# A change to a kernel

A Trainium2 kernel in Tile for eight cores. Each change is traced through the code before it is run; then its result is given, and at the end why.

## The inputs

From the reference program:

~~~python
kernel_name = 'mk_recurrent_d1_jaxref_r8_b316b1'
~~~

The reference program's inputs, by name, type and shape, before any split over the cores:

~~~text
L0_attn_u: bfloat16 [4, 256, 256]
L0_attn_W_in: bfloat16 [1156, 256]
L0_attn_W_conv: bfloat16 [640, 1, 4]
L0_attn_b_conv: bfloat16 [640]
L0_attn_dt_bias: bfloat16 [4]
L0_attn_A_log: bfloat16 [4]
L0_attn_D: bfloat16 [4]
L0_attn_norm_w: bfloat16 [512]
L0_attn_W_out: bfloat16 [256, 512]
L0_ffn_wg: bfloat16 [256, 8]
L0_ffn_fc1_w: bfloat16 [8, 256, 1024]
L0_ffn_fc1_b: bfloat16 [8, 1024]
L0_ffn_fc2_w: bfloat16 [8, 1024, 256]
L0_ffn_fc2_b: bfloat16 [8, 256]
~~~

## The kernel

This version passes the check below. Parts that the changes do not touch are left out, as marked.

~~~python
import numpy as np
import ml_dtypes
import concourse.bass as bass
import concourse.tile as tile
from concourse import mybir
BF = mybir.dt.bfloat16
F32 = mybir.dt.float32
ACT = mybir.ActivationFunctionType
ALU = mybir.AluOpType
AX = mybir.AxisListType
ET = mybir.EngineType
GROUPS = [list(range(8))]
def input_shard_spec():
    e8 = ("core_a", "core_b", "hbm")
    return {
        "L0_ffn_fc1_w": (e8, None, None),
        "L0_ffn_fc1_b": (e8, None),
        "L0_ffn_fc2_w": (e8, None, None),
        "L0_ffn_fc2_b": (e8, None),
        "L0_attn_dt_bias": ("hbm",),
        "L0_attn_A_log": ("hbm",),
        "L0_attn_D": ("hbm",),
        "L0_attn_norm_w": ("hbm",),
        "L0_attn_W_out": (None, "hbm"),
    }
def kernel(tc, ins, outs):
    nc = tc.nc
    u = ins["L0_attn_u"][:].flatten_outer_dims()
    w_in, w_conv, b_conv = ins["L0_attn_W_in"], ins["L0_attn_W_conv"], ins["L0_attn_b_conv"]
    out = outs[0]
    pt_d = nc.inline_tensor(np.eye(8, dtype=np.float32), name="ptab")
    V, S, G, T = nc.vector, nc.scalar, nc.gpsimd, nc.tensor
    with tc.sbuf_pool(name="sb", bufs=1) as sb, tc.psum_pool(name="ps", bufs=1) as ps:
        def pst(tag, name, shape=(128, 512), dtype=F32):
            return ps.tile(list(shape), dtype, name=name, tag=tag, bufs={"t": 2, "l": 1, "g": 2, "m": 3}[tag])
        def sbt(name, shape, dtype=BF):
# ... lines 37 to 43 stand in the diff
        winz = sbt("winz", [128, 2, 256])
        wdt = sbt("wdt", [2, 256])
        wcv = sbt("wcv", [128, 5, 4])
        fc1 = sbt("fc1", [128, 2, 1024])
        fc2 = sbt("fc2", [128, 8, 256])
        wout = sbt("wout", [128, 2, 256])
        nwr = sbt("nwr", [2, 128])
        dpar = sbt("dpar", [128, 2])
        alog = sbt("alog", [128, 2])
        dtb = sbt("dtb", [128, 2])
        b1 = sbt("b1", [128, 8])
        b2 = sbt("b2", [1, 256])
        bcv = sbt("bcv", [1, 640])
        ident = sbt("ident", [128, 128])
        ustr = sbt("ustr", [128, 128])
        lstr = sbt("lstr", [128, 128])
        n256 = sbt("n256", [128, 128])
        maskn = sbt("maskn", [128, 384])
        iota = sbt("iota", [128, 256])
        uif = sbt("uif", [128, 128], F32)
        onesf = sbt("onesf", [128, 128], F32)
        zero = sbt("zero", [128, 512])
        ones = sbt("ones", [128, 256])
        mean_w = sbt("mean_w", [128, 128])
        epst = sbt("epst", [128, 1], F32)
        onet = sbt("onet", [128, 1], F32)
        mhalf = sbt("mhalf", [128, 1], F32)
        c01 = sbt("c01", [128, 2], F32)
# ... lines 72 to 78 stand in the diff
        ssend = sbt("ssend", [128, 260])
        srecv = sbt("srecv", [128, 8, 260])
        full = sbt("full", [128, 8, 256])
        def bc128(ap):
            return ap[:].unsqueeze(0).to_broadcast([128, 2])
        with tc.manual_schedule(engines={ET.SP}):
# ... lines 85 to 102 stand in the diff
            sy(out=xo[:], in_=u[bass.ds(pid * 128, 128), :])
        ENG = {ET.PE, ET.Activation, ET.DVE, ET.Pool}
        with tc.manual_schedule(engines=ENG):
            S.preload_act_table_set("natural_log_exp_and_others")
            S.dma_start(out=wg[:], in_=ins["L0_ffn_wg"][:, :].rearrange("(k p) e -> p k e", p=128))
# ... lines 108 to 114 stand in the diff
            V.memset(ones[:], 1.0)
            V.memset(onesf[:], 1.0)
            V.memset(epst[:], 1e-5)
            V.memset(onet[:], 1.0)
            V.memset(mhalf[:], -0.5)
            V.memset(c01[:, 0:1], 0.0)
            V.memset(c01[:, 1:2], 1.0)
# ... lines 122 to 223 stand in the diff
            wdr = sbt("wdr", [128, 2, 2], F32)
            wds = sbt("wds", [128, 2, 2, 2])
            wdmS = sbt("wdmS", [128, 2], F32)
            S.copy(out=wdmS[:], in_=wdm[:])
            G.tensor_tensor(out=wdr[:], in0=wdT[:], in1=wdmS[:].unsqueeze(1).to_broadcast([128, 2, 2]), op=ALU.subtract)
# ... lines 229 to 237 stand in the diff
                e.tensor_scalar(out=P[:, j, :], in0=iota[:], scalar1=posc[:, j:j + 1], scalar2=None, op0=ALU.is_equal)
# ... lines 239 to 293 stand in the diff
            for k in range(2):
# ... lines 295 to 319 stand in the diff
                G.tensor_tensor(out=diag[:, t0 * 4:t1 * 4], in0=ident[:].unsqueeze(1).to_broadcast([128, n, 128]),
# ... lines 321 to 347 stand in the diff
                    for k in range(2):
                        T.matmul(xp[:, i, :], winT[:, k, 256 + t * 128:384 + t * 128], xmT[:, k, :], start=(k == 0), stop=(k == 1))
                V.tensor_copy(out=xpre[:, ts[0]:ts[0] + len(ts), 4:260], in_=xp[:, 0:len(ts), :])
            xc = sbt("xc", [128, 2, 256])
            bc = sbt("bc", [64, 2, 256])
            th = sbt("th", [128, 4, 256])
            def conv_bc():
                bcp = pst("m", "bcp", (64, 2, 256))
                for i in range(2):
                    for k in range(4):
                        T.matmul(bcp[:, i, :], diag[:, 8 + k, i * 64:(i + 1) * 64], xpre[:, 2, 1 + k:257 + k], start=(k == 0), stop=False)
                    T.matmul(bcp[:, i, :], bcx[:, 256 + i * 64:320 + i * 64], onerow, start=False, stop=True)
                S.activation(out=th[0:64, 2:4, :], in_=bcp[:], func=ACT.Tanh, scale=0.5)
                V.scalar_tensor_tensor(out=bc[:], in0=th[0:64, 2:4, :], scalar=1.0, in1=bcp[:], op0=ALU.add, op1=ALU.mult)
            def conv_x():
                cp = pst("m", "cp", (128, 2, 256))
                for t in range(2):
                    for k in range(4):
                        T.matmul(cp[:, t, :], diag[:, t * 4 + k, :], xpre[:, t, 1 + k:257 + k], start=(k == 0), stop=False)
                    T.matmul(cp[:, t, :], bcx[:, t * 128:(t + 1) * 128], onerow, start=False, stop=True)
                S.activation(out=th[:, 0:2, :], in_=cp[:], func=ACT.Tanh, scale=0.5)
                V.scalar_tensor_tensor(out=xc[:], in0=th[:, 0:2, :], scalar=1.0, in1=cp[:], op0=ALU.add, op1=ALU.mult)
            hT = sbt("hT", [128, 8, 256])
            def ffn1(mm):
                hp = pst("g", f"hp{mm}", (128, 2, 256))
                for i in range(2):
                    m = mm * 2 + i
                    for k in range(2):
                        T.matmul(hp[:, i, :], fc1[:, k, m:1024:8], dT[:, k, :], start=(k == 0), stop=(k == 1))
                for i in range(2):
                    m = mm * 2 + i
# ... lines 379 to 384 stand in the diff
            T.matmul(cc_p[:, 0, :], uif[:], adt[:, 0, :], start=True, stop=True)
            T.matmul(cc_p[:, 1, :], uif[:], adt[:, 1, :], start=True, stop=False)
            T.matmul(cc_p[:, 1, :], onesf[:], adt[:, 0, :], start=False, stop=True)
            cown = sbt("cown", [128, 2, 2], F32)
            csb = sbt("csb", [128, 2, 3, 2])
            cr1 = sbt("cr1", [128, 2, 2], F32)
            bias = sbt("bias", [128, 2, 2], F32)
            V.tensor_copy(out=cown[:], in_=cc_p[:])
            G.tensor_copy(out=csb[:, :, 0, :], in_=cown[:])
            G.tensor_tensor(out=cr1[:], in0=cown[:], in1=csb[:, :, 0, :], op=ALU.subtract)
# ... lines 395 to 412 stand in the diff
            z8 = sbt("z8", [128, 8], F32)
            V.tensor_reduce(out=z8[:], in_=ex[:, :, 0:8], axis=AX.X, op=ALU.add)
# ... lines 415 to 456 stand in the diff
                    j = jj * 2 + i
                    for c in range(2):
                        T.matmul(yp[:, i, :], PT[:, c, j * 128:(j + 1) * 128], eo[:, c, :], start=(c == 0), stop=(c == 1))
                if jj % 2 == 0:
# ... lines 461 to 466 stand in the diff
            cc.wait_inc(recv, n, acquire=[yrecv[:]])
        with tc.manual_schedule(engines=ENG):
            zs = sbt("zs", [128, 2, 256])
            zt = sbt("zt", [128, 2, 256])
            wzp = pst("t", "wzp", (128, 2, 256), BF)
            for k in range(2):
                for t in range(2):
                    T.transpose(wzp[:, k, t * 128:(t + 1) * 128], winz[:, t, k * 128:(k + 1) * 128], ident[:])
            V.tensor_copy(out=winT[:, :, 0:256], in_=wzp[:])
            zp = pst("m", "zp", (128, 2, 256))
            for t in range(2):
                for k in range(2):
                    T.matmul(zp[:, t, :], winT[:, k, t * 128:(t + 1) * 128], xmT[:, k, :], start=(k == 0), stop=(k == 1))
            S.activation(out=zt[:], in_=zp[:], func=ACT.Tanh, scale=0.5)
            V.scalar_tensor_tensor(out=zs[:], in0=zt[:], scalar=1.0, in1=zp[:], op0=ALU.add, op1=ALU.mult)
            g_p = pst("m", "g_p", (128, 384))
            T.matmul(g_p[:, 0:256], bc[:, 0, 0:128], bc[:, 1, :], start=True, stop=True)
            T.matmul(g_p[:, 256:384], bc[:, 0, 128:256], bc[:, 1, 128:256], start=True, stop=True)
            Gm = sbt("Gm", [128, 384])
            V.tensor_scalar(out=Gm[:], in0=g_p[:], scalar1=0.125, scalar2=None, op0=ALU.mult)
            xkp = pst("t", "xkp", (128, 4, 128), BF)
            for j in range(2):
                for h in range(2):
                    T.transpose(xkp[:, j * 2 + h, :], xc[:, h, j * 128:(j + 1) * 128], ident[:])
            xtk = sbt("xtk", [128, 4, 128])
            V.tensor_tensor(out=xtk[:], in0=xkp[:], in1=dt[:].unsqueeze(2).to_broadcast([128, 4, 128]), op=ALU.mult)
            MT = sbt("MT", [128, 2, 384])
            V.tensor_tensor(out=MT[:], in0=E[:], in1=Gm[:].unsqueeze(1).to_broadcast([128, 2, 384]), op=ALU.mult)
            y_p = pst("m", "y_p", (128, 2, 256))
            for h in range(2):
                T.matmul(y_p[:, h, :], dI[:, h, :], xc[:, h, :], start=True, stop=False)
                T.matmul(y_p[:, h, :], xtk[:, h, :], MT[:, h, 0:256], start=False, stop=False)
                T.matmul(y_p[:, h, 128:256], xtk[:, 2 + h, :], MT[:, h, 256:384], start=False, stop=True)
            gT = sbt("gT", [128, 2, 256])
            V.tensor_tensor(out=gT[:], in0=y_p[:], in1=zs[:], op=ALU.mult)
            gsq = sbt("gsq", [128, 2, 256])
            V.tensor_tensor(out=gsq[:], in0=gT[:], in1=gT[:], op=ALU.mult)
            nw_p = pst("t", "nw_p", (128, 2), BF)
            T.transpose(nw_p[:], nwr[:], ident[0:2, 0:2])
            nwc = sbt("nwc", [128, 2], F32)
            V.tensor_copy(out=nwc[:], in_=nw_p[:])
            wop = pst("t", "wop", (128, 2, 256), BF)
            for c in range(2):
                for t in range(2):
                    T.transpose(wop[:, c, t * 128:(t + 1) * 128], wout[:, t, c * 128:(c + 1) * 128], ident[:])
            woT = sbt("woT", [128, 2, 256])
            V.tensor_tensor(out=woT[:], in0=wop[:], in1=nwc[:].unsqueeze(2).to_broadcast([128, 2, 256]), op=ALU.mult)
            ms_p = pst("l", "ms_p", (128, 2))
            s_p = pst("m", "s_p", (128, 2, 256))
            for j in range(2):
                for c in range(2):
                    T.matmul(ms_p[:, j:j + 1], gsq[:, c, j * 128:(j + 1) * 128], ones[:, 0:1], start=(c == 0), stop=(c == 1))
                for c in range(2):
                    T.matmul(s_p[:, j, :], gT[:, c, j * 128:(j + 1) * 128], woT[:, c, :], start=(c == 0), stop=(c == 1))
            S.copy(out=ssend[:, 0:256], in_=s_p[:, bass.ds(1 - apar, 1), :].rearrange("p a f -> p (a f)"))
            moth = sbt("moth", [128, 1], F32)
            S.copy(out=moth[:], in_=ms_p[:, bass.ds(1 - apar, 1)])
            V.tensor_copy(out=ssend[:, 256:257], in_=moth[:])
            V.tensor_tensor(out=ssend[:, 257:258], in0=moth[:], in1=ssend[:, 256:257], op=ALU.subtract)
            smine = sbt("smine", [128, 256], F32)
            mmine = sbt("mmine", [128, 1], F32)
            S.copy(out=smine[:], in_=s_p[:, bass.ds(apar, 1), :].rearrange("p a f -> p (a f)"))
            S.copy(out=mmine[:], in_=ms_p[:, bass.ds(apar, 1)])
            V.memset(ssend[:, 258:260], 0.0)
        with tc.collective(replica_groups=GROUPS, shared_outs=[srecv[:]], sems=1, stream="c") as cc:
            (recv,) = cc.sems
            n = cc.remote_dma_broadcast_einops(srecv[:], ssend[:], remote_sem=recv, repeat="R p f -> S p R f")
            cc.wait_inc(recv, n, acquire=[srecv[:]])
        with tc.manual_schedule(engines=ENG):
            peer = (apid // 2) * 2 + (1 - apar)
            sth = sbt("sth", [128, 260], F32)
            S.copy(out=sth[:], in_=srecv[:, bass.ds(peer, 1), :].rearrange("p a f -> p (a f)"))
            msv = sbt("msv", [128, 1], F32)
            V.tensor_scalar(out=msv[:], in0=sth[:, 256:257], scalar1=mmine[:], scalar2=sth[:, 257:258], op0=ALU.add, op1=ALU.add)
            V.tensor_scalar(out=msv[:], in0=msv[:], scalar1=1.0 / 512.0, scalar2=4e-5, op0=ALU.mult, op1=ALU.add)
            rrs = sbt("rrs", [128, 1], F32)
            G.tensor_tensor(out=rrs[:], in0=msv[:], in1=mhalf[:], op=ALU.pow)
            s_sb = sbt("s_sb", [128, 256], F32)
            V.tensor_tensor(out=s_sb[:], in0=smine[:], in1=sth[:, 0:256], op=ALU.add)
            V.tensor_scalar(out=s_sb[:], in0=s_sb[:], scalar1=rrs[:], scalar2=0.5, op0=ALU.mult, op1=ALU.mult)
            fy = pst("g", "fy", (128, 256))
            for r in range(8):
                T.matmul(fy[:], ident[:], yrecv[:, r, :], start=(r == 0), stop=(r == 7))
            ft = sbt("ft", [128, 256], F32)
            S.activation(out=ft[:], in_=fy[:], func=ACT.Tanh, scale=0.5)
            pr = sbt("pr", [128, 256], F32)
            V.scalar_tensor_tensor(out=pr[:], in0=ft[:], scalar=1.0, in1=fy[:], op0=ALU.add, op1=ALU.mult)
            V.tensor_tensor(out=pr[:], in0=pr[:], in1=s_sb[:], op=ALU.mult)
            fin = sbt("fin", [128, 256])
            V.tensor_tensor(out=fin[:], in0=pr[:], in1=xo[:], op=ALU.add)
# ... lines 557 to 561 left out
~~~

## The check

Each version is built for the chip and then run in the instruction-level simulator with its race detector on. The run must end, and the outputs must be finite and agree with the reference within bounds. A version can fail by a data race, a semaphore race, a deadlock, NaN or inf, wrong values, a read of memory that it has not written, or a refusal by the build. The simulator fills memory that was never written with NaN and refuses most reads of bytes that still belong to an earlier tile. Tile gives a tile its slot at its first write; tiles of one tag take their slots in the order in which the code first writes them, while other ready work may be reordered; a deadlock over slots is found when the kernel is built.

## Change 1, to the kernel above

~~~diff
--- before.py
+++ after.py
@@ -37,7 +37,6 @@
             return sb.tile(list(shape), dtype, name=name)
         x = sbt("x", [128, 8, 256])
         ptab = sbt("ptabt", [128, 8], F32)
-        xm = sbt("xm", [128, 2, 256])
         xo = sbt("xo", [128, 256])
         wg = sbt("wg", [128, 2, 8])
         winx = sbt("winx", [128, 3, 256])
@@ -72,7 +71,7 @@
         mkp = sbt("mkp", [128, 17])
         xpre = sbt("xpre", [128, 3, 260])
         onerow = ones[0:1, :]
-        xr = u.rearrange("(p n) d -> p n d", n=8)
+        xr = u.rearrange("(n p) d -> p n d", p=128)
         sy = nc.sync.dma_start
         ysend = sbt("ysend", [128, 8, 256])
         yrecv = sbt("yrecv", [128, 8, 256])
@@ -85,18 +84,18 @@
             for q in range(4):
                 sy(out=x[:, 2 * q:2 * q + 2, :], in_=xr[:, 2 * q:2 * q + 2, :])
             sy(out=winx[:, 2, :], in_=w_in[1024:1152, :])
+            sy(out=wcv[:], in_=w_conv[:, 0, :].rearrange("(t p) k -> p t k", p=128))
             pid = nc.sync.partition_id()
             par = pid % 2
             sy(out=winx[:, 0:2, :], in_=w_in[bass.ds(par * 256 + 512, 256), :].rearrange("(t p) d -> p t d", p=128))
-            sy(out=wcv[:], in_=w_conv[:, 0, :].rearrange("(t p) k -> p t k", p=128))
             sy(out=alog[:], in_=bc128(ins["L0_attn_A_log"]))
             sy(out=dtb[:], in_=bc128(ins["L0_attn_dt_bias"]))
             sy(out=fc1[:], in_=ins["L0_ffn_fc1_w"][0].rearrange("(k p) h -> p k h", p=128))
             sy(out=b1[:], in_=ins["L0_ffn_fc1_b"][0].rearrange("(p m) -> p m", m=8))
             sy(out=bcv[:], in_=b_conv[:].unsqueeze(0))
-            sy(out=winz[:], in_=w_in[bass.ds(par * 256, 256), :].rearrange("(t p) d -> p t d", p=128))
             sy(out=b2[:], in_=ins["L0_ffn_fc2_b"][:, :])
             sy(out=fc2[:], in_=ins["L0_ffn_fc2_w"][0].rearrange("(p m) d -> p m d", m=8))
+            sy(out=winz[:], in_=w_in[bass.ds(par * 256, 256), :].rearrange("(t p) d -> p t d", p=128))
             sy(out=dpar[:], in_=bc128(ins["L0_attn_D"]))
             sy(out=nwr[:], in_=ins["L0_attn_norm_w"][:].rearrange("(c p) -> c p", p=128))
             sy(out=wout[:], in_=ins["L0_attn_W_out"][:, :].rearrange("(t p) c -> p t c", p=128))
@@ -108,7 +107,6 @@
             apid = nc.scalar.partition_id()
             apar = apid % 2
             S.dma_start(out=ptab[:], in_=pt_d[bass.ds(apid, 1), :].to_broadcast([128, 8]))
-            S.dma_start(out=xm[:], in_=u[bass.ds((apid // 2) * 256, 256), :].rearrange("(j p) d -> p j d", p=128))
             S.dma_start(out=wdt[:], in_=w_in[bass.ds(apar * 2 + 1152, 2), :])
             V.memset(zero[:], 0.0)
             V.memset(mean_w[:], 1.0 / 256.0)
@@ -122,102 +120,123 @@
             V.memset(mkp[:, 0:1], 0.0)
             V.memset(xpre[:, :, 0:4], 0.0)
             V.memset(maskn[:, 128:256], 0.0)
+            wgs = sbt("wgs", [128, 2, 3, 10])
+            V.memset(wgs[:, :, 0, 9:10], 1.0)
+            V.memset(wgs[:, :, 1:3, 9:10], 0.0)
+            vpid = nc.vector.partition_id()
+            vb = vpid // 2
+            ppid = nc.tensor.partition_id()
+            pb = ppid // 2
             def tri(out_, in_, step, cm, op, fill, n=128):
                 G.affine_select(out=out_, in_=in_, pattern=[[step, n]], compare_op=op, fill=fill, base=0, channel_multiplier=cm)
             tri(ident[:], ones[:, 0:128], -1, 1, ALU.is_equal, 0.0)
             G.iota(iota[:], pattern=[[1, 256]], base=-256, channel_multiplier=0, allow_small_or_imprecise_dtypes=True)
             tri(ustr[:], ones[:, 0:128], 1, -1, ALU.is_gt, 0.0)
             tri(lstr[:], ones[:, 0:128], -1, 1, ALU.is_gt, 0.0)
+            G.tensor_scalar(out=n256[:], in0=ident[:], scalar1=-256.0, scalar2=None, op0=ALU.mult)
+            tri(uif[:], onesf[:], 1, -1, ALU.is_ge, 0.0)
+            t2 = sbt("t2", [6, 2])
+            G.tensor_tensor(out=t2[:], in0=ident[0:6, 0:2], in1=ident[0:6, 2:4], op=ALU.add)
+            G.tensor_tensor(out=t2[:], in0=t2[:], in1=ident[0:6, 4:6], op=ALU.add)
+            sel = sbt("sel", [6, 2, 128])
+            G.tensor_copy(out=sel[:], in_=t2[:].unsqueeze(2).to_broadcast([6, 2, 128]))
+            G.tensor_scalar(out=maskn[:, 0:128], in0=lstr[:], scalar1=-1e30, scalar2=None, op0=ALU.mult)
+            G.tensor_scalar(out=maskn[:, 256:384], in0=lstr[:], scalar1=-1e30, scalar2=None, op0=ALU.mult)
             dz = pst("m", "dz")
             def dummy(n, w=512):
                 for _ in range(n):
                     T.matmul(dz[:, 0:w], zero[:, 0:128], zero[:, 0:w], start=True, stop=True)
             dummy(3)
+            st = sbt("st", [128, 8, 6], F32)
+            xT = sbt("xT", [128, 2, 1024])
+            lg_sb = sbt("lgs", [128, 8, 10], F32)
+            def x_t(q, e):
+                tp = pst("t", f"xtp{q}", (128, 2, 256), BF)
+                for k in range(2):
+                    for jj in range(2):
+                        T.transpose(tp[:, k, jj * 128:(jj + 1) * 128], x[:, 2 * q + jj, k * 128:(k + 1) * 128], ident[:])
+                if e is S:
+                    S.copy(out=xT[:, :, q * 256:(q + 1) * 256], in_=tp[:])
+                else:
+                    V.tensor_copy(out=xT[:, :, q * 256:(q + 1) * 256], in_=tp[:])
+            def stats(j):
+                V.bn_stats(out=st[:, j, :], in_=x[:, j, :])
+            x_t(0, S)
             wmp = pst("l", "wmp", (128, 8))
             for k in range(2):
                 T.matmul(wmp[:], mean_w[:], wg[:, k, :], start=(k == 0), stop=(k == 1))
-            wgs = sbt("wgs", [128, 2, 3, 9])
             r0 = sbt("r0", [128, 2, 8], F32)
+            wgo = sbt("wgo", [128, 2, 3, 8], F32)
+            stats(0)
             V.tensor_tensor(out=r0[:], in0=wg[:], in1=wmp[:].unsqueeze(1).to_broadcast([128, 2, 8]), op=ALU.subtract)
-            G.tensor_copy(out=wgs[:, :, 0, 0:8], in_=r0[:])
-            G.tensor_tensor(out=r0[:], in0=r0[:], in1=wgs[:, :, 0, 0:8], op=ALU.subtract)
-            G.tensor_copy(out=wgs[:, :, 1, 0:8], in_=r0[:])
-            G.tensor_tensor(out=wgs[:, :, 2, 0:8], in0=r0[:], in1=wgs[:, :, 1, 0:8], op=ALU.subtract)
-            wgo = sbt("wgo", [128, 2, 3, 8], F32)
-            G.tensor_tensor(out=wgo[:], in0=wgs[:, :, :, 0:8],
+            x_t(1, V)
+            V.tensor_copy(out=wgs[:, :, 0, 0:8], in_=r0[:])
+            V.tensor_tensor(out=r0[:], in0=r0[:], in1=wgs[:, :, 0, 0:8], op=ALU.subtract)
+            x_t(2, S)
+            V.tensor_copy(out=wgs[:, :, 1, 0:8], in_=r0[:])
+            V.tensor_tensor(out=wgs[:, :, 2, 0:8], in0=r0[:], in1=wgs[:, :, 1, 0:8], op=ALU.subtract)
+            V.tensor_tensor(out=wgo[:], in0=wgs[:, :, :, 0:8],
                             in1=ptab[:].unsqueeze(1).unsqueeze(1).to_broadcast([128, 2, 3, 8]), op=ALU.mult)
-            st = sbt("st", [128, 10, 6], F32)
-            xT = sbt("xT", [128, 2, 1024])
-            lg = pst("l", "lg", (128, 8, 27))
-            lg_sb = sbt("lgs", [128, 8, 9], F32)
+            stats(1)
+            with nc.allow_low_precision("one-hot sum is exact"):
+                V.tensor_reduce(out=wgs[:, :, :, 8:9], in_=wgo[:], axis=AX.X, op=ALU.add)
+            x_t(3, S)
+            lg = pst("l", "lg", (128, 8, 30))
             def logits(q):
                 for j in (2 * q, 2 * q + 1):
                     for k in range(2):
                         T.matmul(lg[:, j, :], xT[:, k, j * 128:(j + 1) * 128], wgs[:, k].rearrange("p t e -> p (t e)"),
                                  start=(k == 0), stop=(k == 1))
+            stats(2)
+            stats(3)
+            ss = sbt("ss", [128, 4], F32)
+            sj = sbt("sj", [128, 256])
+            for j in range(4, 8):
+                S.activation(out=sj[:], in_=x[:, j, :], func=ACT.Square, accum_out=ss[:, j - 4:j - 3])
             for q in range(4):
-                tp = pst("t", f"xtp{q}", (128, 2, 256), BF)
-                for k in range(2):
-                    for jj in range(2):
-                        T.transpose(tp[:, k, jj * 128:(jj + 1) * 128], x[:, 2 * q + jj, k * 128:(k + 1) * 128], ident[:])
-                S.copy(out=xT[:, :, q * 256:(q + 1) * 256], in_=tp[:])
-                if q < 3:
-                    for jj in range(2):
-                        V.bn_stats(out=st[:, 2 * q + jj, :], in_=x[:, 2 * q + jj, :])
-                if q == 2:
-                    with nc.allow_low_precision("one-hot sum is exact"):
-                        V.tensor_reduce(out=wgs[:, :, :, 8:9], in_=wgo[:], axis=AX.X, op=ALU.add)
-                dummy(1)
-                if q == 3:
-                    for qq in range(3):
-                        logits(qq)
-            logits(3)
+                logits(q)
+            dummy(3)
             V.tensor_reduce(out=lg_sb[:], in_=lg[:].rearrange("p n (t e) -> p n e t", t=3), axis=AX.X, op=ALU.add)
-            V.bn_stats(out=st[:, 6, :], in_=x[:, 6, :])
             gt = sbt("gt", [128, 8, 8])
             V.tensor_tensor(out=gt[:], in0=lg_sb[:, :, 0:8], in1=lg_sb[:, :, 8:9].to_broadcast([128, 8, 8]), op=ALU.is_gt)
-            V.bn_stats(out=st[:, 7, :], in_=x[:, 7, :])
-            mu = sbt("mu", [128, 10, 1], F32)
-            df = sbt("df", [128, 10, 1], F32)
-            m2 = sbt("m2", [128, 10, 1], F32)
-            rs = sbt("rs", [128, 10], F32)
-            nmr = sbt("nmr", [128, 10], F32)
-            lv = sbt("lv", [128, 10], F32)
+            smv = lg_sb[:, 4:8, 9:10]
+            V.tensor_scalar(out=st[:, 4:8, 1:2], in0=smv, scalar1=1.0 / 256.0, scalar2=None, op0=ALU.mult)
+            mu = sbt("mu", [128, 8, 1], F32)
+            df = sbt("df", [128, 8, 1], F32)
+            m2 = sbt("m2", [128, 8, 1], F32)
+            rs = sbt("rs", [128, 8], F32)
+            nmr = sbt("nmr", [128, 8], F32)
+            lv = sbt("lv", [128, 8], F32)
             rank = sbt("rank", [128, 8], F32)
             V.tensor_reduce(out=rank[:], in_=gt[:], axis=AX.X, op=ALU.add)
-            V.bn_stats(out=st[:, 8, :], in_=xm[:, 0, :])
+            V.tensor_scalar(out=st[:, 4:8, 4:5], in0=smv, scalar1=1.0 / 256.0, scalar2=None, op0=ALU.mult)
             mk = mkp[:, 1:17]
             V.tensor_tensor(out=mk.rearrange("p (s n) -> p s n", s=2), in0=rank[:].unsqueeze(1).to_broadcast([128, 2, 8]),
                             in1=c01[:].unsqueeze(2).to_broadcast([128, 2, 8]), op=ALU.is_equal)
+            sm2 = sbt("sm2", [128, 4], F32)
+            V.scalar_tensor_tensor(out=sm2[:], in0=smv[:, :, 0], scalar=-1.0 / 256.0, in1=smv[:, :, 0], op0=ALU.mult, op1=ALU.mult)
             sc = sbt("sc", [128, 17])
             V.tensor_tensor_scan(out=sc[:], data0=ones[:, 0:17], data1=mkp[:], initial=0.0, op0=ALU.mult, op1=ALU.add)
-            V.bn_stats(out=st[:, 9, :], in_=xm[:, 1, :])
-            G.tensor_scalar(out=n256[:], in0=ident[:], scalar1=-256.0, scalar2=None, op0=ALU.mult)
             pos = pst("l", "pos", (128, 2, 8))
             T.matmul(pos[:], n256[:], mk, start=True, stop=False)
-            T.matmul(pos[:], ident[:], sc[:, 0:16], start=False, stop=False)
-            T.matmul(pos[:], ustr[:], sc[:, 8:17:8].unsqueeze(2).to_broadcast([128, 2, 8]), start=False, stop=False)
-            T.matmul(pos[:, 1, :], lstr[:], sc[:, 8:9].to_broadcast([128, 8]), start=False, stop=True)
+            T.matmul(pos[:], ustr[:], mk, start=False, stop=False)
+            T.matmul(pos[:], ones[:, 0:128], sc[:, 0:16], start=False, stop=True)
             V.tensor_tensor(out=df[:], in0=st[:, :, 1:2], in1=st[:, :, 4:5], op=ALU.subtract)
-            V.tensor_tensor(out=m2[:], in0=st[:, :, 2:3], in1=st[:, :, 5:6], op=ALU.add)
+            V.tensor_tensor(out=m2[:, 0:4], in0=st[:, 0:4, 2:3], in1=st[:, 0:4, 5:6], op=ALU.add)
             posc = sbt("posc", [128, 8], F32)
             V.tensor_reduce(out=posc[:], in_=pos[:].rearrange("p s n -> p n s"), axis=AX.X, op=ALU.min)
+            V.tensor_tensor(out=m2[:, 4:8, 0], in0=sm2[:], in1=ss[:], op=ALU.add)
             V.scalar_tensor_tensor(out=df[:], in0=df[:], scalar=64.0, in1=df[:], op0=ALU.mult, op1=ALU.mult)
             winT = sbt("winT", [128, 2, 640])
             wdT = sbt("wdT", [128, 2, 2])
             wbp = pst("t", "wbp", (128, 2, 386), BF)
             for k in range(2):
-                for t in range(3):
+                T.transpose(wbp[:, k, 384:386], wdt[:, k * 128:(k + 1) * 128], ident[0:2, 0:2])
+                T.transpose(wbp[:, k, 256:384], winx[:, 2, k * 128:(k + 1) * 128], ident[:])
+            for k in range(2):
+                for t in range(2):
                     T.transpose(wbp[:, k, t * 128:(t + 1) * 128], winx[:, t, k * 128:(k + 1) * 128], ident[:])
-                T.transpose(wbp[:, k, 384:386], wdt[:, k * 128:(k + 1) * 128], ident[0:2, 0:2])
             S.copy(out=wdT[:], in_=wbp[:, :, 384:386])
-            S.copy(out=winT[:, :, 256:640], in_=wbp[:, :, 0:384])
-            mtr = pst("t", "mtr", (128, 2, 2, 128), BF)
-            for k in range(2):
-                for j in range(2):
-                    T.transpose(mtr[:, k, j, :], xm[:, j, k * 128:(k + 1) * 128], ident[:])
-            xmr = sbt("xmr", [128, 2, 2, 128])
-            S.copy(out=xmr[:], in_=mtr[:])
             wdm = pst("m", "wdm", (128, 2))
             for k in range(2):
                 T.matmul(wdm[:], mean_w[:], wdT[:, k, :], start=(k == 0), stop=(k == 1))
@@ -229,9 +248,11 @@
             G.tensor_copy(out=wds[:, :, 0, :], in_=wdr[:])
             G.tensor_tensor(out=wds[:, :, 1, :], in0=wdr[:], in1=wds[:, :, 0, :], op=ALU.subtract)
             dt_p = pst("m", "dt_p", (128, 2, 4))
-            for j in range(2):
-                for k in range(2):
-                    T.matmul(dt_p[:, j, :], xmr[:, k, j, :], wds[:, k].rearrange("p t h -> p (t h)"), start=(k == 0), stop=(k == 1))
+            def dt_mm():
+                for j in range(2):
+                    for k in range(2):
+                        T.matmul(dt_p[:, j, :], xT[:, k, bass.ds(pb * 256 + j * 128, 128)], wds[:, k].rearrange("p t h -> p (t h)"),
+                                 start=(k == 0), stop=(k == 1))
             P = sbt("P", [128, 8, 256])
             pa = sbt("pa", [128, 256])
             def onehot(e, j):
@@ -239,55 +260,67 @@
             onehot(V, 0)
             V.tensor_tensor(out=m2[:], in0=m2[:], in1=df[:], op=ALU.add)
             onehot(G, 5)
+            onehot(G, 7)
             S.activation(out=lv[:], in_=m2[:, :, 0], func=ACT.Ln, scale=1.0 / 256.0, bias=epst[:])
             S.activation(out=rs[:], in_=lv[:], func=ACT.Exp, scale=-0.5)
-            S.activation(out=pa[:], in_=iota[:], func=ACT.Abs, scale=-1.0, bias=posc[:, 6:7])
-            S.activation(out=P[:, 6, :], in_=pa[:], func=ACT.Relu, scale=-1.0, bias=onet[:])
             V.tensor_tensor(out=mu[:], in0=st[:, :, 1:2], in1=st[:, :, 4:5], op=ALU.add)
             onehot(V, 1)
             V.scalar_tensor_tensor(out=nmr[:], in0=mu[:, :, 0], scalar=-0.5, in1=rs[:], op0=ALU.mult, op1=ALU.mult)
+            aug = sbt("aug", [128, 8, 6])
+            V.tensor_copy(out=aug[:, :, 0], in_=rs[:])
+            V.tensor_copy(out=aug[:, :, 2], in_=nmr[:])
+            onehot(V, 2)
+            V.tensor_tensor(out=aug[:, :, 1], in0=rs[:], in1=aug[:, :, 0], op=ALU.subtract)
+            V.tensor_tensor(out=aug[:, :, 3], in0=nmr[:], in1=aug[:, :, 2], op=ALU.subtract)
             dv0, dv, da, de, du, dl, dd, dr, dq, dt = [sbt("sp%d" % i, [128, 4], F32) for i in range(10)]
-            V.tensor_reduce(out=dv0[:], in_=dt_p[:].rearrange("p j (t h) -> p (j) h t", t=2), axis=AX.X, op=ALU.add)
-            onehot(V, 2)
+            v22 = lambda t: t[:].rearrange("p (j h) -> p j h", j=2)
+            S.activation(out=pa[:], in_=iota[:], func=ACT.Abs, scale=-1.0, bias=posc[:, 6:7])
+            S.activation(out=P[:, 6, :], in_=pa[:], func=ACT.Relu, scale=-1.0, bias=onet[:])
+            onehot(V, 3)
             m1 = sbt("m1", [128, 8], F32)
             V.tensor_reduce(out=m1[:], in_=lg_sb[:, :, 0:8], axis=AX.X, op=ALU.max)
-            V.tensor_tensor(out=dv[:].rearrange("p (j h) -> p j h", j=2), in0=dv0[:].rearrange("p (j h) -> p j h", j=2),
-                            in1=rs[:, 8:10].unsqueeze(2).to_broadcast([128, 2, 2]), op=ALU.mult)
-            onehot(V, 3)
-            V.tensor_tensor(out=dv[:].rearrange("p (j h) -> p j h", j=2), in0=dv[:].rearrange("p (j h) -> p j h", j=2),
-                            in1=dtb[:].unsqueeze(1).to_broadcast([128, 2, 2]), op=ALU.add)
+            V.tensor_reduce(out=v22(dv0), in_=dt_p[:].rearrange("p j (t h) -> p j h t", t=2), axis=AX.X, op=ALU.add)
+            onehot(V, 4)
+            V.tensor_tensor(out=v22(dv), in0=v22(dv0), in1=rs[:, bass.ds(vb * 2, 2)].unsqueeze(2).to_broadcast([128, 2, 2]), op=ALU.mult)
             qd = sbt("qd", [128, 8, 9], F32)
-            V.tensor_tensor(out=qd[:], in0=lg_sb[:], in1=m1[:].unsqueeze(2).to_broadcast([128, 8, 9]), op=ALU.subtract)
+            V.tensor_tensor(out=qd[:], in0=lg_sb[:, :, 0:9], in1=m1[:].unsqueeze(2).to_broadcast([128, 8, 9]), op=ALU.subtract)
+            V.tensor_tensor(out=v22(dv), in0=v22(dv), in1=dtb[:].unsqueeze(1).to_broadcast([128, 2, 2]), op=ALU.add)
+            V.tensor_tensor(out=qd[:], in0=qd[:], in1=rs[:].unsqueeze(2).to_broadcast([128, 8, 9]), op=ALU.mult)
             V.scalar_tensor_tensor(out=da[:], in0=dv[:], scalar=-1.0, in1=dv[:], op0=ALU.mult, op1=ALU.min)
-            V.tensor_tensor(out=qd[:], in0=qd[:], in1=rs[:, 0:8].unsqueeze(2).to_broadcast([128, 8, 9]), op=ALU.mult)
+            xnm = sbt("xnm", [128, 2, 256])
+            def own_norm(j):
+                V.tensor_scalar(out=xnm[:, j, :], in0=x[:, bass.ds(vb * 2 + j, 1), :].rearrange("p a f -> p (a f)"),
+                                scalar1=rs[:, bass.ds(vb * 2 + j, 1)], scalar2=nmr[:, bass.ds(vb * 2 + j, 1)],
+                                op0=ALU.mult, op1=ALU.add)
+            own_norm(0)
             aexp = sbt("aexp", [128, 2], F32)
             S.activation(out=aexp[:], in_=alog[:], func=ACT.Exp)
-            S.activation(out=de[:], in_=da[:], func=ACT.Exp)
-            onehot(V, 4)
-            onehot(V, 7)
-            V.tensor_scalar(out=du[:], in0=de[:], scalar1=1.0, scalar2=None, op0=ALU.add)
             ex = sbt("ex", [128, 8, 9], F32)
             S.activation(out=ex[:], in_=qd[:], func=ACT.Exp)
+            S.activation(out=de[:], in_=da[:], func=ACT.Exp)
+            V.tensor_scalar(out=du[:], in0=de[:], scalar1=1.0, scalar2=None, op0=ALU.add)
+            own_norm(1)
             S.activation(out=dl[:], in_=du[:], func=ACT.Ln)
             S.preload_act_table_set("gelu_and_others")
-            aug = sbt("aug", [128, 8, 6])
-            G.tensor_copy(out=aug[:, :, 0], in_=rs[:, 0:8])
-            G.tensor_copy(out=aug[:, :, 2], in_=nmr[:, 0:8])
-            G.tensor_tensor(out=aug[:, :, 1], in0=rs[:, 0:8], in1=aug[:, :, 0], op=ALU.subtract)
-            G.tensor_tensor(out=aug[:, :, 3], in0=nmr[:, 0:8], in1=aug[:, :, 2], op=ALU.subtract)
-            xnm = sbt("xnm", [128, 2, 256])
-            for j in range(2):
-                V.tensor_scalar(out=xnm[:, j, :], in0=xm[:, j, :], scalar1=rs[:, 8 + j:9 + j], scalar2=nmr[:, 8 + j:9 + j],
-                                op0=ALU.mult, op1=ALU.add)
+            wcx = sbt("wcx", [128, 3, 4])
+            bcx = sbt("bcx", [1, 384])
+            S.copy(out=wcx[:, 2, :], in_=wcv[:, 4, :])
+            S.copy(out=wcx[:, 0:2, :], in_=wcv[:, bass.ds(apar * 2, 2), :])
+            S.copy(out=winT[:, :, 256:640], in_=wbp[:, :, 0:384])
+            S.copy(out=bcx[:, 0:256], in_=bcv[:, bass.ds(apar * 256, 256)])
+            S.copy(out=bcx[:, 256:384], in_=bcv[:, 512:640])
             dps = [pst("g", f"dp{i}", (128, 256)) for i in range(2)]
-            order = (0, 1, 2, 5, 3, 4, 6, 7)
+            sl_p = pst("l", "sl_p", (128, 2, 4))
+            order = (0, 1, 5, 2, 3, 4, 6, 7)
             for n, j in enumerate(order):
+                if n == 2:
+                    dt_mm()
+                if n == 7:
+                    for i in range(2):
+                        for jj in range(8):
+                            T.matmul(sl_p[:, i, :], P[:, jj, i * 128:(i + 1) * 128], aug[:, jj, 0:4], start=(jj == 0), stop=(jj == 7))
                 for i in range(2):
                     T.matmul(dps[i][:], P[:, j, i * 128:(i + 1) * 128], x[:, j, :], start=(n == 0), stop=(n == 7))
-            sl_p = pst("l", "sl_p", (128, 2, 4))
-            for i in range(2):
-                for j in range(8):
-                    T.matmul(sl_p[:, i, :], P[:, j, i * 128:(i + 1) * 128], aug[:, j, 0:4], start=(j == 0), stop=(j == 7))
             sl = sbt("sl", [128, 4], F32)
             V.tensor_reduce(out=sl[:], in_=sl_p[:].rearrange("p i (a t) -> p (i a) t", t=2), axis=AX.X, op=ALU.add)
             mtp = pst("m", "mtp", (128, 2, 2, 128), BF)
@@ -295,25 +328,28 @@
                 for j in range(2):
                     T.transpose(mtp[:, k, j, :], xnm[:, j, k * 128:(k + 1) * 128], ident[:])
             dn = sbt("dn", [128, 2, 256])
-            V.tensor_scalar(out=dn[:, 0, :], in0=dps[0][:], scalar1=sl[:, 0:1], scalar2=sl[:, 1:2], op0=ALU.mult, op1=ALU.add)
-            S.activation(out=dn[:, 1, :], in_=dps[1][:], func=ACT.Identity, scale=sl[:, 2:3], bias=sl[:, 3:4])
-            xmT = sbt("xmT", [128, 2, 256])
-            V.tensor_copy(out=xmT[:], in_=mtp[:].rearrange("p k j l -> p k (j l)"))
+            for i in range(2):
+                V.tensor_scalar(out=dn[:, i, :], in0=dps[i][:], scalar1=sl[:, 2 * i:2 * i + 1], scalar2=sl[:, 2 * i + 1:2 * i + 2],
+                                op0=ALU.mult, op1=ALU.add)
+            PT = sbt("PT", [128, 2, 1024])
+            ptp = []
+            def p_t(i):
+                tp = pst("t", f"ptp{i}", (128, 1024), BF)
+                for j in range(8):
+                    T.transpose(tp[:, j * 128:(j + 1) * 128], P[:, j, i * 128:(i + 1) * 128], ident[:])
+                ptp.append(tp)
             dT = sbt("dT", [128, 2, 256])
             dtp = pst("t", "dtp", (128, 2, 256), BF)
             for i in range(2):
                 for k in range(2):
                     T.transpose(dtp[:, k, i * 128:(i + 1) * 128], dn[:, i, k * 128:(k + 1) * 128], ident[:])
-            V.tensor_copy(out=dT[:, 0, :], in_=dtp[:, 0, :])
-            S.copy(out=dT[:, 1, :], in_=dtp[:, 1, :])
+            V.tensor_copy(out=dT[:], in_=dtp[:])
+            xmT = sbt("xmT", [128, 2, 256])
+            V.tensor_copy(out=xmT[:], in_=mtp[:].rearrange("p k j l -> p k (j l)"))
+            p_t(0)
+            S.copy(out=PT[:, 0, :], in_=ptp[0][:])
             b1f = sbt("b1f", [128, 8], F32)
             G.tensor_copy(out=b1f[:], in_=b1[:])
-            wcx = sbt("wcx", [128, 3, 4])
-            bcx = sbt("bcx", [1, 384])
-            S.copy(out=wcx[:, 0:2, :], in_=wcv[:, bass.ds(apar * 2, 2), :])
-            S.copy(out=bcx[:, 0:256], in_=bcv[:, bass.ds(apar * 256, 256)])
-            S.copy(out=wcx[:, 2, :], in_=wcv[:, 4, :])
-            S.copy(out=bcx[:, 256:384], in_=bcv[:, 512:640])
             diag = sbt("diag", [128, 12, 128])
             def mk_diag(t0, t1):
                 n = (t1 - t0) * 4
@@ -321,27 +357,15 @@
                                 in1=wcx[:, t0:t1].rearrange("p t k -> p (t k)").unsqueeze(2).to_broadcast([128, n, 128]), op=ALU.mult)
             mk_diag(2, 3)
             mk_diag(0, 2)
-            tri(uif[:], onesf[:], 1, -1, ALU.is_ge, 0.0)
-            t2 = sbt("t2", [6, 2])
-            G.tensor_tensor(out=t2[:], in0=ident[0:6, 0:2], in1=ident[0:6, 2:4], op=ALU.add)
-            G.tensor_tensor(out=t2[:], in0=t2[:], in1=ident[0:6, 4:6], op=ALU.add)
-            sel = sbt("sel", [6, 2, 128])
-            G.tensor_copy(out=sel[:], in_=t2[:].unsqueeze(2).to_broadcast([6, 2, 128]))
-            G.tensor_scalar(out=maskn[:, 0:128], in0=lstr[:], scalar1=-1e30, scalar2=None, op0=ALU.mult)
-            G.tensor_scalar(out=maskn[:, 256:384], in0=lstr[:], scalar1=-1e30, scalar2=None, op0=ALU.mult)
-            dph = sbt("dph", [128, 2], F32)
-            G.tensor_scalar(out=dph[:], in0=dpar[:], scalar1=0.5, scalar2=None, op0=ALU.mult)
-            dI = sbt("dI", [128, 2, 128])
-            G.tensor_tensor(out=dI[:], in0=ident[:].unsqueeze(1).to_broadcast([128, 2, 128]),
-                            in1=dph[:].unsqueeze(2).to_broadcast([128, 2, 128]), op=ALU.mult)
-            V.tensor_scalar(out=dd[:], in0=du[:], scalar1=-1.0, scalar2=1e-30, op0=ALU.add, op1=ALU.add)
-            V.reciprocal(out=dr[:], in_=dd[:])
-            V.tensor_tensor(out=dr[:], in0=dr[:], in1=de[:], op=ALU.mult)
-            V.scalar_tensor_tensor(out=dq[:], in0=dl[:], scalar=1e-30, in1=dr[:], op0=ALU.add, op1=ALU.mult)
-            V.scalar_tensor_tensor(out=dt[:], in0=dv[:], scalar=0.0, in1=dq[:], op0=ALU.max, op1=ALU.add)
+            def softplus():
+                V.tensor_scalar(out=dd[:], in0=du[:], scalar1=-1.0, scalar2=1e-30, op0=ALU.add, op1=ALU.add)
+                V.reciprocal(out=dr[:], in_=dd[:])
+                V.tensor_tensor(out=dr[:], in0=dr[:], in1=de[:], op=ALU.mult)
+                V.scalar_tensor_tensor(out=dq[:], in0=dl[:], scalar=1e-30, in1=dr[:], op0=ALU.add, op1=ALU.mult)
+                V.scalar_tensor_tensor(out=dt[:], in0=dv[:], scalar=0.0, in1=dq[:], op0=ALU.max, op1=ALU.add)
+                V.scalar_tensor_tensor(out=adt[:], in0=v22(dt), scalar=-1.0,
+                                       in1=aexp[:].unsqueeze(1).to_broadcast([128, 2, 2]), op0=ALU.mult, op1=ALU.mult)
             adt = sbt("adt", [128, 2, 2], F32)
-            V.scalar_tensor_tensor(out=adt[:], in0=dt[:].rearrange("p (j h) -> p j h", j=2), scalar=-1.0,
-                                   in1=aexp[:].unsqueeze(1).to_broadcast([128, 2, 2]), op0=ALU.mult, op1=ALU.mult)
             def proj(ts):
                 xp = pst("m", f"xp{ts[0]}", (128, 2, 256))
                 for i, t in enumerate(ts):
@@ -379,6 +403,7 @@
                     S.activation(out=hT[:, m, :], in_=hp[:, i, :], func=ACT.Gelu, bias=b1f[:, m:m + 1])
             proj((2,))
             ffn1(0)
+            softplus()
             proj((0, 1))
             ffn1(1)
             cc_p = pst("l", "cc_p", (128, 2, 2))
@@ -395,18 +420,6 @@
             G.tensor_copy(out=csb[:, :, 1, :], in_=cr1[:])
             G.tensor_tensor(out=csb[:, :, 2, :], in0=cr1[:], in1=csb[:, :, 1, :], op=ALU.subtract)
             G.tensor_scalar(out=bias[:], in0=cown[:], scalar1=-1.0, scalar2=None, op0=ALU.mult)
-            conv_bc()
-            ffn1(2)
-            conv_x()
-            ffn1(3)
-            S.preload_act_table_set("exp_and_others")
-            PT = sbt("PT", [128, 2, 1024])
-            def p_t(i):
-                tp = pst("t", f"ptp{i}", (128, 1024), BF)
-                for j in range(8):
-                    T.transpose(tp[:, j * 128:(j + 1) * 128], P[:, j, i * 128:(i + 1) * 128], ident[:])
-                V.tensor_copy(out=PT[:, i, :].rearrange("c (p n) -> c p n", n=8), in_=tp[:].rearrange("c (n p) -> c p n", n=8))
-            p_t(0)
             e8 = sbt("e8", [128, 8, 8], F32)
             for j in range(8):
                 V.max(out=e8[:, j, :], in_=ex[:, j, 0:8])
@@ -415,42 +428,52 @@
             p1 = sbt("p1", [128, 8], F32)
             V.reciprocal(out=p1[:], in_=z8[:])
             gs = sbt("gs", [128, 8], F32)
-            G.tensor_tensor(out=gs[:], in0=e8[:, :, 0], in1=e8[:, :, 1], op=ALU.add)
-            G.tensor_tensor(out=gs[:], in0=gs[:], in1=p1[:], op=ALU.mult)
-            G.tensor_scalar(out=gs[:], in0=gs[:], scalar1=1e-9, scalar2=None, op0=ALU.max)
+            V.tensor_tensor(out=gs[:], in0=e8[:, :, 0], in1=e8[:, :, 1], op=ALU.add)
+            V.tensor_tensor(out=gs[:], in0=gs[:], in1=p1[:], op=ALU.mult)
+            V.tensor_scalar(out=gs[:], in0=gs[:], scalar1=1e-9, scalar2=None, op0=ALU.max)
             V.reciprocal(out=gs[:], in_=gs[:])
             ga = sbt("ga", [128, 8], F32)
             G.tensor_tensor(out=ga[:], in0=ex[:, :, 8], in1=p1[:], op=ALU.mult)
             G.tensor_tensor(out=ga[:], in0=ga[:], in1=gs[:], op=ALU.mult)
             G.tensor_copy(out=aug[:, :, 4], in_=ga[:])
             G.tensor_tensor(out=aug[:, :, 5], in0=ga[:], in1=aug[:, :, 4], op=ALU.subtract)
+            ffn1(2)
+            ffn1(3)
+            conv_bc()
+            conv_x()
+            S.preload_act_table_set("exp_and_others")
+            ct_p = pst("t", "ct_p", (6, 2, 128), BF)
+            for j in range(2):
+                T.transpose(ct_p[:, j, :], csb[:, j].rearrange("p t h -> p (t h)"), ident[:])
+            cT = sbt("cT", [6, 256])
+            V.tensor_copy(out=cT[:], in_=ct_p[:].rearrange("p j l -> p (j l)"))
             p_t(1)
+            V.tensor_copy(out=PT[:, 1, :], in_=ptp[1][:])
             gc_p = pst("l", "gc_p", (128, 2, 2))
             for i in range(2):
                 for j in range(8):
                     T.matmul(gc_p[:, i, :], P[:, j, i * 128:(i + 1) * 128], aug[:, j, 4:6], start=(j == 0), stop=(j == 7))
             gc = sbt("gc", [128, 2], F32)
             V.tensor_reduce(out=gc[:], in_=gc_p[:], axis=AX.X, op=ALU.add)
-            ct_p = pst("t", "ct_p", (6, 2, 128), BF)
-            for j in range(2):
-                T.transpose(ct_p[:, j, :], csb[:, j].rearrange("p t h -> p (t h)"), ident[:])
-            cT = sbt("cT", [6, 256])
-            V.tensor_copy(out=cT[:], in_=ct_p[:].rearrange("p j l -> p (j l)"))
-            eo = sbt("eo", [128, 2, 256])
-            for i in range(2):
-                ep = pst("g", f"ep{i}", (128, 256))
-                T.matmul(ep[:], onerow[:, 0:128], b2[:], start=True, stop=False)
-                for m in range(8):
-                    T.matmul(ep[:], hT[:, m, i * 128:(i + 1) * 128], fc2[:, m, :], start=False, stop=(m == 7))
-                V.tensor_scalar(out=eo[:, i, :], in0=ep[:], scalar1=gc[:, i:i + 1], scalar2=None, op0=ALU.mult)
             E = sbt("E", [128, 2, 384])
-            for h in range(2):
+            def decays(h):
                 dif = pst("m", f"dif{h}", (128, 384))
                 T.matmul(dif[:], ident[:], maskn[:], start=True, stop=False)
                 T.matmul(dif[:, 0:256], sel[:, h, :], cT[:], start=False, stop=False)
                 T.matmul(dif[:, 256:384], sel[:, h, :], cT[:, 128:256], start=False, stop=True)
                 S.activation(out=E[:, h, 0:256], in_=dif[:, 0:256], func=ACT.Exp, bias=bias[:, 0, h:h + 1])
                 S.activation(out=E[:, h, 256:384], in_=dif[:, 256:384], func=ACT.Exp, bias=bias[:, 1, h:h + 1])
+            eo = sbt("eo", [128, 2, 256])
+            def ffn2(i):
+                ep = pst("g", f"ep{i}", (128, 256))
+                T.matmul(ep[:], onerow[:, 0:128], b2[:], start=True, stop=False)
+                for m in range(8):
+                    T.matmul(ep[:], hT[:, m, i * 128:(i + 1) * 128], fc2[:, m, :], start=False, stop=(m == 7))
+                V.tensor_scalar(out=eo[:, i, :], in0=ep[:], scalar1=gc[:, i:i + 1], scalar2=None, op0=ALU.mult)
+            ffn2(0)
+            decays(0)
+            ffn2(1)
+            decays(1)
             for jj in range(4):
                 yp = pst("g", f"yp{jj}", (128, 2, 256))
                 for i in range(2):
@@ -461,6 +484,11 @@
                     V.tensor_copy(out=ysend[:, jj * 2:jj * 2 + 2, :], in_=yp[:])
                 else:
                     S.copy(out=ysend[:, jj * 2:jj * 2 + 2, :], in_=yp[:])
+            dph = sbt("dph", [128, 2], F32)
+            G.tensor_scalar(out=dph[:], in0=dpar[:], scalar1=0.5, scalar2=None, op0=ALU.mult)
+            dI = sbt("dI", [128, 2, 128])
+            G.tensor_tensor(out=dI[:], in0=ident[:].unsqueeze(1).to_broadcast([128, 2, 128]),
+                            in1=dph[:].unsqueeze(2).to_broadcast([128, 2, 128]), op=ALU.mult)
         with tc.collective(replica_groups=GROUPS, shared_outs=[yrecv[:]], sems=1, stream="a") as cc:
             (recv,) = cc.sems
             n = cc.remote_dma_broadcast_einops(yrecv[:], ysend[:], remote_sem=recv, rearrange="R p S f -> S p R f")
~~~

### Trace

1. The hunks, in the diff's order.
 - Setup: tile `xm` is removed; `xr` becomes `"(n p) d -> p n d"`, so a token is `n*128 + p`.
 - SP queue: the loads of `wcv` and `winz` move.
 - ACT queue: the load of `xm` is removed.
 - Front: `wgs` grows to [128,2,3,10] with a ones column; `vb` and `pb` come from partition ids; the Pool constants `n256`, `uif`, `sel` and `maskn` move up; `lg` becomes (128,8,30); `x_t`, `stats` and Square sums replace the old loop; `st`, `mu`, `rs` and others shrink from 10 to 8 columns; `pos` has three new matmuls; `wbp` is reordered; `mtr` and `xmr` go.
 - `dt_p`: its matmuls move into a function `dt_mm()`.
 - Middle: the one-hots, `aug`, the softplus chain and `own_norm` are reordered; `dt_mm()` and the `sl_p` matmuls go into the `order` loop.
 - Back: `dn`, `dT`, `PT`, `p_t`, `softplus()`, `ffn2`, `decays`, `ct_p`, `dph` and `dI` move or are rewritten.

2. Token layout. Does anything still expect `p*8+n`? `PT[:, i, :]` now copies `ptp[i]` flat, so column `j*128+p` holds token `j*128+p`. `yp` uses `PT[:, c, j*128:(j+1)*128]`, which is block j under the new order, and `ysend[:, j, :]` holds that block. The residual `xo` is read from `u[pid*128 ...]`, which is the same block. This closes.

3. Position count. `ustr` keeps f > p, so `ustr` against `mk` gives, for output partition m, the selected tokens with p < m in the same column. `sc` is the inclusive scan of `mkp`, whose column 0 is zero, so `sc[:, 0:16]` is exclusive. The all-ones stationary operand sums it over all partitions.
 - Column 0: no earlier columns, prefix over partitions only.
 - Column 8 (s=1, n=0): the total of all s=0 columns plus the prefix.
 - Column 15: everything before it.
 With `n256` a selected token lands in -256..-1, which are the values of `iota`; an unselected entry stays at 0 or above. The three matmuls form one group with one `start=True`. This is right.

4. Statistics. Column 9 of `wgs` is 1 in term 0 and 0 in terms 1 and 2, so `lg_sb[:, :, 9]` is the sum of x. For j in 4..7, `st` fields 1 and 4 are both sum/256, so `df` is 0 and `mu * -0.5` is minus the mean. `sm2 + ss` is sumsq - sum²/256, and Ln takes it with scale 1/256. Fields 2 and 5 of columns 4..7 are never written; are they read? The read is `st[:, 0:4, 2:3]` and `st[:, 0:4, 5:6]` only. This closes. `wgs[..., 8:9]` is written by the reduce before `logits`, and `wgo` before that reduce.

5. PSUM tag `l` has one slot. First writes come as `wmp`, `lg`, `pos`, `sl_p`, `cc_p`, `gc_p`, `ms_p`. The last read of each precedes the next first write: `r0` before `lg`, the `lg_sb` reduce before `pos`, the `posc` reduce before `sl_p`, the `sl` reduce before `cc_p`. No cycle here. `lg` takes 8*30*4 = 960 bytes, inside a 2 KiB bank.

6. Tag `t` has two slots; up to the first collective its tiles are `xtp0`..`xtp3`, `wbp`, `dtp`, `ptp0`, `ct_p`, `ptp1`. `wbp` is held until `S.copy(out=winT[:, :, 256:640], ...)`, which stands before `p_t(0)`; `dtp` can take the slot of `xtp3`. `ct_p` follows the read of `dtp`, and `ptp1` follows the copy of `ptp0`. This closes.

7. Tag `m`: `dz`, `wdm`, then `dt_p`. Who writes `dt_p`, and when? The matmuls are now the body of `def dt_mm():`; the definition alone emits nothing. The one call is in the loop over `order`: `if n == 2: dt_mm()`. The read is `V.tensor_reduce(out=v22(dv0), in_=dt_p[:].rearrange("p j (t h) -> p j h t", t=2), ...)`, which stands after `onehot(V, 3)`.
 Walking the Python in order: `dt_p = pst(...)`, `def dt_mm`, `P`, `pa`, `def onehot`, `onehot(V, 0)`, ..., `onehot(V, 3)`, `m1`, then the reduce of `dt_p`. After it come `dv`, `qd`, `own_norm`, the ACT copies, `dps`, and only then the loop. Trips n=0 and n=1 issue their matmuls; n=2 issues `dt_mm()`. So the reduce is traced well before the first write.

8. Could an unseen line call `dt_mm()` earlier? Between the hunk ending at `def onehot(e, j):` and the next, beginning at `onehot(V, 0)`, stands exactly one line, the printed `e.tensor_scalar(out=P[:, j, :], ...)`. The hunk then runs without a break to the loop. No call is hidden.

9. Could another engine's timing repair it? Dependencies are taken from the order in which instructions are traced. With the read traced first, there is no read-after-write edge from the matmuls to the reduce; a write-after-read edge instead makes the matmuls follow the reduce. VectorE therefore reads `dt_p` before any matmul into it on every schedule. `dt_p` also has no slot at that moment, since a slot comes with the first write. The bytes are never written, or belong to an earlier tile of tag `m`.

10. Effect downstream: `dv0` feeds `dv`, `da`, `de`, `dt` and `adt`. Were the read let through, NaN or stale values would follow; the read itself is met first.

11. Remaining places. `own_norm` reads `x`, `rs` and `nmr` after their writes, with VectorE's own register `vb`. `softplus()` is called after `proj((2,))`, with `adt` and `aexp` already named, and before `cc_p` uses `adt`. `ptp` entries exist when copied. `sl_p` at n=7 reads `aug[:, jj, 0:4]` and all eight `P[:, jj, :]`, written earlier; its bank differs from those of the open `dps` groups, so neither clears the other's bits, which the Trainium skill's PSUM page ties to bank and quadrant. `dI` is written before `y_p`. No second fault shows.

12. Weighing: the early read of `dt_p` is certain on every schedule. It may be reported when the kernel is built or when it is simulated, but its nature is a read of a tile that nothing has written. NaN later, or a build stall because the tile has no slot, are the lesser alternatives. The forecast is a failure by an unwritten read.

Verdict before the run: it reads memory that it has not written, or goes out of bounds (chance of passing: 3 in 100).

### Result

The version read memory that it had not written, or went out of bounds.

~~~text
concourse.bass_interp.WorkerFailure: Worker process crashed during simulation: 1 (exit code 1), 2 (exit code 1), 3 (exit code 1), 4 (exit code 1), 5 (exit code 1), 6 (exit code 1), 7 (exit code 1)
Worker 1 raised RuntimeError: Attempt to read data for psum tensor dt_p_327 (id: 11) accessed memory that's uninitialized
(The other workers' errors are in this exception's `raised`, and on stderr.)
~~~

## Trying a fix

Step 7 found this fault: the message's psum tensor `dt_p_327` is `dt_p`, reduced into `dv0` before `dt_mm()` is called. A repair must trace that call ahead of the reduce. Calling it there once and dropping the call from the `order` loop leaves every other order intact.

~~~diff
--- before.py
+++ after.py
@@ -280,4 +280,5 @@
             m1 = sbt("m1", [128, 8], F32)
             V.tensor_reduce(out=m1[:], in_=lg_sb[:, :, 0:8], axis=AX.X, op=ALU.max)
+            dt_mm()
             V.tensor_reduce(out=v22(dv0), in_=dt_p[:].rearrange("p j (t h) -> p j h t", t=2), axis=AX.X, op=ALU.add)
             onehot(V, 4)
@@ -314,6 +315,4 @@
             order = (0, 1, 5, 2, 3, 4, 6, 7)
             for n, j in enumerate(order):
-                if n == 2:
-                    dt_mm()
                 if n == 7:
                     for i in range(2):
~~~

The four `dt_p` matmuls are now traced after `xT` and `wds` are written and before the reduce, so the reduce waits for them. Tag `m` has three slots, enough for `dz`, `wdm` and `dt_p`, and nothing before the loop waits on a later matmul. The remaining risk is a second fault in code that the early stop hid, such as the register-offset operands with `pb` and `vb` or the numeric bounds. A pass is likely. Chance of passing: 86 in 100.

The patched version passed the check.

The pass confirms that tracing `dt_mm()` ahead of the reduce removes the read of unwritten bytes and that no second fault failed the check; the patched version was not run on a chip. The patch cures the fault with a true write-then-read dependency. It gives up the placement of these matmuls after two trips of the `order` loop. Tracing those two trips and then `dt_mm()` before the reduce would be another place to mend.

## Why change 1 failed

Tile draws its dependencies in the order in which the Python emits instructions, and a `def` emits nothing until it is called. Before change 1 the matmul loops stood straight after `dt_p = pst(...)`, which protected the reduce.

A chip would be harmed too (not run): the Trainium skill's PSUM page says that nothing resets PSUM data within a process, so the reduce would take stale values, or zeros in a fresh process's first kernel.

The trace in hindsight. The forecast before the run was right. Step 7 decided it, and step 8 excluded a hidden call.

One sentence of step 3 is too broad: a selected token lands in -256..-1 only while fewer than 256 selected tokens stand before it; a later one lands at 0 or above and matches no value of `iota`. Step 1 counts three new matmuls for `pos`, but the one with `n256` is unchanged; two new ones replace three old ones. Neither slip touches the verdict.

Step 12 left open whether the build or the simulator would report the fault, and ranked a build stall as a lesser alternative. The failing run settles that: the build finished and the read failed in simulation. Step 9's remark that `dt_p` had no slot at the read led to no refusal by the build. Step 11 saw no second fault, and the patched version passed with those places unchanged.

To carry over. When a change moves a tile's writes into a helper function, check for each read of that tile that the calls which write the bytes it takes are emitted before it; the position of the `def` orders nothing.
